# A change to a kernel

A Trainium2 kernel in raw Bass. Each change is traced through the code before it is run; then its result is given, and at the end why.

## The inputs

From the reference program:

~~~python
kernel_name = 'mk_macaron_d1_jaxref_r8_852e16'
~~~

The reference program's inputs, by name, type and shape:

~~~text
L0_attn_h: float32 [1, 2048, 256]
L0_attn_Wq: float32 [256, 256]
L0_attn_bq: float32 [256]
L0_attn_Wk: float32 [256, 256]
L0_attn_bk: float32 [256]
L0_attn_Wv: float32 [256, 256]
L0_attn_bv: float32 [256]
L0_attn_Wo: float32 [256, 256]
L0_attn_bo: float32 [256]
L0_ffn_gate_W_packed: int32 [2048, 128]
L0_ffn_gate_scales: float32 [2048, 8]
L0_ffn_up_W_packed: int32 [2048, 128]
L0_ffn_up_scales: float32 [2048, 8]
L0_ffn_down_W_packed: int32 [256, 1024]
L0_ffn_down_scales: float32 [256, 64]
~~~

## The kernel

This version passes the check below. Parts that the changes do not touch are left out, as marked.

~~~python
from contextlib import ExitStack
from itertools import count
import concourse.bass as bass
from concourse import mybir
F32 = mybir.dt.float32
F32R = mybir.dt.float32r
BF16 = mybir.dt.bfloat16
# ... lines 8 to 13 stand in the diff
P = 128
T, H, F = 2048, 256, 2048
NH = 16
HD = H // NH
EPS = 1e-5
TT = T // P
BT = 512
NB = T // BT
SUB = BT // P
PL = 2
NQ = F // P
GT = 4
NG = NQ // GT
BLK = 16
GELU_C, GELU_A = 0.7978845608028654, 0.044715
PASSES = ((0, 0), (0, 1), (1, 0))
MASKED = -1e30
CREDIT = 2
# ... lines 32 to 39 stand in the diff
PRING = 8
VW = 34
def build_program(nc, h, Wq, bq, Wk, bk, Wv, bv, Wo, bo, gW, gS, uW, uS, dW, dS, out):
    nc.disable_value_cache = True
    outer = ExitStack()
    def tensors(stack, phase):
        return lambda name, shape, dt: stack.enter_context(nc.sbuf_tensor(f"{phase}_{name}", shape, dt))
    with outer:
        sb = tensors(outer, "all")
        x = sb("x", [P, TT, H], F32)
        heads = sb("heads", [P, TT, H], F32)
        w_hi = sb("w_hi", [P, 3 * NG, PL, GT * P], F32R)
        w_lo = sb("w_lo", [P, 3 * NG, PL, GT * P], F32R)
        w_part = (w_hi, w_lo)
        ident = sb("ident", [P, P], F32)
        stats = sb("stats", [P, TT, 6], F32)
        mean_var = sb("mean_var", [P, TT, 2], F32)
        var_eps = sb("var_eps", [P, TT], F32)
# ... lines 58 to 65 stand in the diff
        def norm_stats(b):
            for i in range(SUB):
                t = b * SUB + i
                last = nc.vector.bn_stats(stats[:, bass.ds(t, 1), :].rearrange("p o c -> p (o c)"),
                                          x[:, bass.ds(t, 1), :].rearrange("p o c -> p (o c)"))
            return last
        def norm_vector(dve, s):
            for t in range(TT):
                last = nc.vector.bn_aggr(mean_var[:, t, :], stats[:, t, :])
# ... lines 75 to 97 left out
        def dequantise(s):
            with ExitStack() as st:
                tb = tensors(st, "dequant")
                codes = tb("codes", [P, 3 * NG, GT, P], I32)
                scales = tb("scales", [P, 2, NG, GT, P // BLK], F32)
                d_scales = tb("d_scales", [P, 2, F // 32], F32)
                identb = tb("identb", [P, P], BF16)
                byte = tb("byte", [P, 2, GT * P], BF16)
                wide = tb("wide", [P, 2, GT, P], F32)
# ... lines 107 to 113 stand in the diff
                    return w.rearrange("(c p two) j -> p c two j", p=P, two=2)
                with nc.Block() as block:
                    @block.sync
                    def _(sp):
                        for m, sc in ((0, gS), (1, uS)):
                            sp.dma_start(scales[:, m, :, :, :].rearrange("p g (c two) b -> p (g c) two b", two=2),
                                         rows(sc)).then_inc(s["scales"], 16)
                        sp.dma_start(d_scales[:, :, :], dS.rearrange("(hh p) b -> p hh b", p=P)).then_inc(s["scales"], 16)
# ... lines 122 to 129 left out
                        for t in range(0, TT, 4):
                            sp.dma_start(x[:, t:t + 4, :], h[0, t * P:(t + 4) * P, :].rearrange("(t p) c -> p t c", p=P)
                                         ).then_inc(s["x"], 16)
                        sp.wait_ge(s["x"], 16 * (TT // 4))
                    @block.gpsimd
                    def _(pool):
                        nc.gpsimd.memset(ident[:, :], 0.0).then_inc(s["ident"], 1)
                        pool.wait_ge(s["ident"], 1)
                        nc.gpsimd.affine_select(out=ident[:, :], in_=ident[:, :], compare_op=ALU.not_equal, fill=1.0,
# ... lines 139 to 147 stand in the diff
                            g, m = divmod(n, 3)
                            if n >= 2:
                                act.wait_ge(s["turned_s"], n - 1)
# ... lines 151 to 153 left out
                            if m < 2:
                                nc.scalar.activation(to, src.unsqueeze(3).broadcast_to([P, GT, P // BLK, BLK]),
                                                     ACT.Copy).then_inc(s["wide"], 2)
# ... lines 157 to 181 left out
                    def _(pe):
                        pe.wait_ge(s["ident"], 3)
                        for n in range(NGR):
# ... lines 185 to 187 left out
                            for i in range(GT):
                                last = nc.tensor.transpose(psum[:, n % 2, i * HALF:(i + 1) * HALF].bitcast(BF16),
                                                           byte[:, n % 2, i * P:(i + 1) * P], identb[:, :])
                            last.then_inc(s["turned_c"], 1)
                            pe.wait_ge(s["wide"], 2 * n + 2)
                            if n >= 2:
                                pe.wait_ge(s["weight"], n - 1)
                            for i in range(GT):
                                last = nc.tensor.transpose(psum[:, 2 + n % 2, i * P:(i + 1) * P], wide[:, n % 2, i, :],
                                                           ident[:, :])
# ... lines 198 to 226 stand in the diff
        def ffn(phase, s, store):
            with ExitStack() as st:
                tb = tensors(st, phase)
                xb = tb("xb", [P, SUB, H], F32)
                xt = tb("xt", [P, 2, 2, PL, BT], F32R)
                inner = tb("inner", [P, 2, 2, BT], F32R)
                arg = tb("arg", [P, 2, BT], F32)
                act_out = tb("act_out", [P, 2, BT], F32)
                ACC = 6
# ... lines 236 to 240 left out
                with nc.Block() as block:
# ... lines 242 to 247 left out
                            turn_tensor(xb, 4).then_inc(s["turned"], 1)
# ... lines 249 to 332 left out
                        def low_part(b, q):
                            u = q % 2
                            dve.wait_ge(s["inner_hi"], b * NQ + q + 1)
                            nc.vector.tensor_tensor(inner[:, 1, u, :], act_out[:, u, :], as_f32(inner[:, 0, u, :]),
                                                    ALU.subtract).then_inc(s["inner_lo"], 1)
# ... lines 338 to 384 left out
                        pool.sem_inc(s["turned"], 1)
                    @block.sync
                    def _(sp):
                        if store:
# ... lines 389 to 392 left out
                            sp.wait_ge(s["stored"], 16 * NB)
        def qkv(s):
            with ExitStack() as st:
                tb = tensors(st, "qkv")
                raw = tb("raw", [P, 3, 2, H], F32)
                wt = tb("wt", [P, 2, 3, PL, H], F32R)
                wfull = tb("wfull", [P, 3, PL, H], F32)
                bias = tb("bias", [P, 2, 2], F32)
                bias_v = tb("bias_v", [P, H], F32)
# ... lines 402 to 418 stand in the diff
                        for m, w in enumerate((Wq, Wk, Wv)):
                            sp.dma_start(raw[:, m, :, :], w.rearrange("(hh p) c -> p hh c", p=P)).then_inc(s["loaded"], 16)
                        for m, b_ in enumerate((bq, bk)):
# ... lines 422 to 452 stand in the diff
                        def turn(use):
                            pe.wait_ge(s["xb"], use + 1)
                            if not isinstance(use, int):
                                pe.wait_ge(s["xt_lo"], use)
                            turn_tensor(xb, 4).then_inc(s["turned"], 1)
                        def block_steps(b, k, following):
                            def rows_of_v(i):
                                pe.wait_ge(s["v"], b * SUB + i + 1)
                                n = 0
                                for pl in range(PL):
                                    for a, c in PASSES:
                                        last = nc.tensor.matmul(psum[:, 6 + i % 2, 0:H], xt[:, k, a, pl, i * P:(i + 1) * P],
                                                                wt[:, c, 2, pl, :], start=(n == 0), stop=(n == 5))
                                        n += 1
                                last.then_inc(s["v_sum"], 1)
# ... lines 468 to 474 stand in the diff
                                        last = nc.tensor.matmul(psum[:, u, :], wt[:, a, kind, pl, half * P:(half + 1) * P],
                                                                xt[:, k, c, pl, :], start=(n == 0), stop=(n == 5))
                                        n += 1
                                last.then_inc(s["unit"], 1)
# ... lines 479 to 483 left out
                        for m in range(3):
                            if m == 2:
                                pe.wait_ge(s["wfull"], 1)
                            for pl in range(PL):
                                for hh in range(2):
                                    last = nc.tensor.transpose(psum[:, 2 * (m % 2) + pl, hh * P:(hh + 1) * P],
                                                               raw[:, m, hh, pl::PL], ident[:, :])
                            last.then_inc(s["wt"], 1)
                        pe.wait_ge(s["wt_lo"], 3)
                        loop(nc.tensor, block_steps)
                    @block.scalar
                    def _(act):
# ... lines 496 to 516 stand in the diff
                        def split(use, k):
# ... lines 518 to 538 stand in the diff
                        for m in range(3):
                            dve.wait_ge(s["wfull"], m + 1)
                            nc.vector.tensor_copy(wt[:, 0, m, :, :], wfull[:, m, :, :]).then_inc(s["wt_hi"], 1)
                            dve.wait_ge(s["wt_hi"], m + 1)
                            nc.vector.tensor_tensor(wt[:, 1, m, :, :], wfull[:, m, :, :], as_f32(wt[:, 0, m, :, :]),
                                                    ALU.subtract).then_inc(s["wt_lo"], 1)
# ... lines 545 to 554 stand in the diff
            NG_A = len(groups)
            steps = [(g, kb) for g, (qt, _) in enumerate(groups) for kb in range(0, SUB * (qt + 1), 2)]
            NS = len(steps)
            begin = [next(d for d, e in enumerate(steps) if e[0] == g) for g in range(NG_A)] + [NS]
            chunks = [(g, i, c) for g, (qt, _) in enumerate(groups) for i in range(SUB) for c in range(qt + 1)]
            AHEAD = 3
            def chunk_steps():
                room = [4 if d < 14 else 3 if d < 48 else 2 for d in range(NS)]
                at, d = [], NS - 1
# ... lines 564 to 604 left out
                return turns, gathers
            turn_job, gather_job = job_numbers()
# ... lines 607 to 627 stand in the diff
                        def load(g):
                            qt, p = groups[g]
# ... lines 630 to 652 stand in the diff
                                if a == d and closed(e) is not None:
                                    max_row(closed(e))
                            if d == chunk_at[-1]:
                                max_row(NG_A - 1)
                            if d >= 1 and ended(d - 1) is not None and ended(d - 1) + SB < NG_A:
# ... lines 658 to 673 stand in the diff
                                for cols, r in ((pick[:, hd * HD:(hd + 1) * HD], row + first), (pick[:, 2 * HD + hd:2 * HD + hd + 1], row + den)):
                                    pool.wait_ge(s["made"], n)
                                    nc.gpsimd.affine_select(out=cols, in_=cols, compare_op=ALU.not_equal, fill=1.0, base=-r,
                                                            pattern=[[-1, cols.shape[1]]], channel_multiplier=1).then_inc(s["made"], 1)
                                    n += 1
                        nc.gpsimd.memset(vals[:, :, :, 0:1], 1.0).then_inc(s["made"], 1)
                        nc.gpsimd.memset(vals[:, :, :, VW - 1:VW], 1.0).then_inc(s["made"], 1)
                        def split_max(g):
# ... lines 682 to 690 stand in the diff
                            qt = groups[g][0]
                            kb += j // 2
                            at = first_query(qt, kb)
                            wide = 2 * P if (qt, kb) == (0, 1) else P
                            t = prob[:, (4 * d + j) % PRING, at:at + wide]
                            pool.wait_ge(s["exp"], 4 * d + j + 1)
                            nc.gpsimd.affine_select(out=t, in_=t, compare_op=ALU.is_ge, fill=0.0, base=P - wide,
                                                    pattern=[[1, wide]], channel_multiplier=-1).then_inc(s["masked"], 1)
# ... lines 699 to 706 left out
                    def _(pe):
# ... lines 708 to 713 left out
                        def score(d, j):
                            g, kb = steps[d]
                            qt, b = groups[g][0], g % SB
                            k, hd = divmod(j, 2)
                            at = first_query(qt, kb + k)
                            n = 4 * d + j
                            if kb == 0 and j == 0:
# ... lines 721 to 751 stand in the diff
                            qt, b = groups[g][0], g % SB
                            pe.wait_ge(s["exp"], 4 * d + 4)
                            done = sum(1 for e, _ in masks if e <= d)
                            if kb >= SUB * qt:
                                pe.wait_ge(s["masked"], done)
                            if kb == 0 and g:
                                pe.wait_ge(s["o_copied"], g)
                            for hd in range(2):
                                for k in range(2):
                                    at = first_query(qt, kb + k)
                                    r = 32 * (2 * hd + k)
                                    last = nc.tensor.matmul(psum[r:r + 32, O0, at:BT], vals[:, b, kb + k, 2 * hd:2 * hd + 32],
                                                            prob[:, (4 * d + 2 * k + hd) % PRING, at:BT], start=(kb == 0),
                                                            stop=(kb == SUB * (qt + 1) - 2), skip_group_check=True)
                            last.then_inc(s["weighted"], 1)
                        def gather(g):
                            pe.wait_ge(s["o_copied"], g + 1)
                            bank = m_bank()
                            for i in range(SUB):
# ... lines 771 to 788 stand in the diff
                                    turn_max(NG_A - 1)
                                if j == 2 and d >= 2 and ended(d - 2) is not None:
# ... lines 791 to 796 left out
                    def _(act):
                        def copy_out(g):
                            act.wait_ge(s["weighted"], begin[g + 1])
# ... lines 800 to 806 stand in the diff
                            for j in range(4):
                                at = first_query(groups[g][0], kb + j // 2)
# ... lines 809 to 815 stand in the diff
                    @block.vector
                    def _(dve):
                        jobs = count()
                        def m_bank():
                            n = next(jobs)
                            dve.wait_ge(s["m_full"], n + 1)
                            return M0 + 2 * (n % MSLOTS), n + 1
                        def maxima(e):
                            g, i, c = chunks[e]
                            qt = groups[g][0]
                            bank, n = m_bank()
                            cols = BT if c < qt else P * (i + 1)
                            nc.vector.tensor_reduce(part_max[:, g % 2, :, i, c], psum[:, bank:bank + 2, 0:cols], AX.X, ALU.max
                                                    ).then_inc(s["m_free"], 1)
                            if e in ends:
                                dve.wait_ge(s["m_free"], n)
                                if g >= 2:
                                    dve.wait_ge(s["max_parts"], g - 1)
                                nc.vector.tensor_reduce(row_max[:, g % 2], part_max[:, g % 2, :, :, 0:qt + 1], AX.X, ALU.max
                                                        ).then_inc(s["row_max"], 1)
                        def turn_max(g):
# ... lines 837 to 843 stand in the diff
                            got = psum[:, bank, 0:SUB * VW].rearrange("p (i c) -> p i c", c=VW)
                            if g:
                                dve.wait_ge(s["m_free"], gather_job[g - 1] + 1)
                            nc.vector.reciprocal(rden[:, :, :], got[:, :, 2 * HD:]).then_inc(s["rden"], 1)
                            dve.wait_ge(s["rden"], g + 1)
                            nc.vector.tensor_tensor(heads[:, qt * SUB:(qt + 1) * SUB, p * 2 * HD:(p + 1) * 2 * HD].rearrange(
                                                        "p i (a c) -> p i a c", c=HD),
# ... lines 851 to 858 stand in the diff
                                if closed(e) is not None:
                                    turn_max(closed(e))
                        for d in range(NS):
                            for j in range(4):
                                for e in chunks_of(d, j):
                                    maxima(e)
# ... lines 865 to 871 left out
        def project(s):
            with ExitStack() as st:
# ... lines 874 to 884 left out
                with nc.Block() as block:
# ... lines 886 to 902 left out
                            turn_tensor(xb, 4).then_inc(s["turned"], 1)
# ... lines 904 to 935 left out
                        act.sem_inc(s["turned"], 1)
# ... lines 937 to 942 left out
                    def _(dve):
# ... lines 944 to 957 left out
                        dve.sem_inc(s["added"], SUB)
                        split(0, 0)
                        dve.wait_ge(s["wfull"], 1)
                        nc.vector.tensor_copy(wt[:, 0, :, :], wfull[:, :, :]).then_inc(s["wt_hi"], 1)
                        dve.wait_ge(s["wt_hi"], 1)
                        nc.vector.tensor_tensor(wt[:, 1, :, :], wfull[:, :, :], as_f32(wt[:, 0, :, :]), ALU.subtract).then_inc(s["wt_lo"], 1)
                        loop(nc.vector, block_steps)
# ... lines 965 to 974 stand in the diff
        dequantise(named("dequant", W_SEMS))
        ffn("ffn1", named("ffn1", F_SEMS), False)
        qkv(named("qkv", Q_SEMS))
        attention(named("attn", A_SEMS))
# ... lines 979 to 998 left out
~~~

## The check

Each version is built for the chip and then run in the instruction-level simulator with its race detector on. The run must end, and the outputs must be finite and agree with the reference within bounds. A version can fail by a data race, a semaphore race, a deadlock, NaN or inf, wrong values, a read of memory that it has not written, or a refusal by the build. The simulator fills memory that was never written with NaN and refuses most reads of bytes that still belong to an earlier tile.

## Change 1, to the kernel above

~~~diff
--- before.py
+++ after.py
@@ -8,6 +8,7 @@
 I32 = mybir.dt.int32
 U8 = mybir.dt.uint8
 U16 = mybir.dt.uint16
+F16 = mybir.dt.float16
 ALU = mybir.AluOpType
 ACT = mybir.ActivationFunctionType
 AX = mybir.AxisListType
@@ -32,8 +33,11 @@
 START = -3e38
 NPAIR = NH // 2
 HALF = 64
-ROWS = 3 * HD
+NPART = 3
+Q_PARTS = (0, 0, 0, 1, 1, 2)
+K_PARTS = (0, 1, 2, 0, 1, 0)
 NKB = T // P
+KR = len(Q_PARTS) * HD
 SB = 4
 SBANKS = 3
 MSLOTS = 2
@@ -58,8 +62,7 @@
         deviation = sb("deviation", [P, TT], F32)
         rstd = sb("rstd", [P, TT], F32)
         psum = outer.enter_context(nc.psum_tensor("psum", [P, 8, BT], F32))
-        q_dram = nc.dram_tensor("q_stack", (NPAIR, P, T), F32, kind="Internal").ap()
-        k_dram = nc.dram_tensor("k_stack", (NPAIR, P, T), F32, kind="Internal").ap()
+        qk_dram = nc.dram_tensor("qk_parts", (2 * NPART, H, T), BF16, kind="Internal").ap()
         v_dram = nc.dram_tensor("v_rows", (NPAIR, P, NKB, 2 * HD), F32, kind="Internal").ap()
         def as_f32(ap):
             return ap.bitcast(F32)
@@ -107,7 +110,6 @@
                 turned = tb("turned", [P, 2, GT * P], U16)
                 mag = tb("mag", [P, 2, PL, GT * P], U16)
                 sign = tb("sign", [P, 2, PL, GT * P], U16)
-                low = tb("low", [P, 2, PL, GT * P], BF16)
                 weight = tb("weight", [P, 2, PL, GT * P], F32)
                 NGR = 3 * NG
                 def rows(w):
@@ -139,9 +141,6 @@
                                                 base=0, pattern=[[-1, P]], channel_multiplier=1).then_inc(s["ident"], 1)
                         pool.wait_ge(s["ident"], 2)
                         nc.gpsimd.tensor_copy(identb[:, :], ident[:, :]).then_inc(s["ident"], 1)
-                        for n in range(NGR):
-                            pool.wait_ge(s["w_hi"], n + 1)
-                            nc.gpsimd.tensor_tensor(w_lo[:, n], weight[:, n % 2], as_f32(w_hi[:, n]), ALU.subtract).then_inc(s["w_lo"], 1)
                     @block.scalar
                     def _(act):
                         def widen(n):
@@ -198,29 +197,28 @@
                             last.then_inc(s["turned_s"], 1)
                     @block.vector
                     def _(dve):
-                        def own(instruction, count):
-                            instruction.then_inc(s["step"], 1)
-                            dve.wait_ge(s["step"], count)
+                        def low_part(n):
+                            dve.wait_ge(s["w_hi"], n + 1)
+                            nc.vector.tensor_tensor(w_lo[:, n], weight[:, n % 2], as_f32(w_hi[:, n]), ALU.subtract).then_inc(s["w_lo"], 1)
                         for n in range(NGR):
-                            code, m, sg, lw = turned[:, n % 2, :], mag[:, n % 2], sign[:, n % 2], low[:, n % 2]
+                            code, m, sg = turned[:, n % 2, :], mag[:, n % 2], sign[:, n % 2]
                             dve.wait_ge(s["turned"], n + 1)
-                            nc.vector.tensor_scalar(m[:, 0, :], code, 0xF8, 6, ALU.bitwise_or, ALU.logical_shift_left)
+                            nc.vector.tensor_scalar(m[:, 0, :], code, 0x07, 9, ALU.bitwise_and, ALU.logical_shift_left)
                             nc.vector.tensor_scalar(sg[:, 0, :], code, 0x08, 12, ALU.bitwise_and, ALU.logical_shift_left)
-                            nc.vector.tensor_scalar(sg[:, 1, :], code, 0x80, 8, ALU.bitwise_and, ALU.logical_shift_left)
-                            own(nc.vector.tensor_scalar(m[:, 1, :], code, 0x70, 0xF80, ALU.bitwise_and, ALU.bitwise_or), 3 * n + 1)
-                            own(nc.vector.tensor_scalar(m[:, 1, :], m[:, 1, :], 2, None, ALU.logical_shift_left), 3 * n + 2)
-                            g8 = m.bitcast(BF16)
-                            own(nc.vector.tensor_scalar(lw, g8, 2.0, -0.25, ALU.mult, ALU.add), 3 * n + 3)
-                            nc.vector.tensor_tensor(g8, g8, lw, ALU.min).then_inc(s["value"], 1)
-                            dve.wait_ge(s["value"], 2 * n + 1)
+                            nc.vector.tensor_scalar(m[:, 1, :], code, 0x70, 5, ALU.bitwise_and, ALU.logical_shift_left)
+                            nc.vector.tensor_scalar(sg[:, 1, :], code, 0x80, 8, ALU.bitwise_and, ALU.logical_shift_left).then_inc(s["step"], 1)
+                            dve.wait_ge(s["step"], n + 1)
                             nc.vector.tensor_tensor(m, m, sg, ALU.bitwise_or).then_inc(s["value"], 1)
-                            dve.wait_ge(s["value"], 2 * n + 2)
+                            if n >= 1:
+                                low_part(n - 1)
+                            dve.wait_ge(s["value"], n + 1)
                             dve.wait_ge(s["turned_s"], n + 1)
                             if n >= 2:
                                 dve.wait_ge(s["w_lo"], n - 1)
-                            nc.vector.scalar_tensor_tensor(weight[:, n % 2], g8, 4.0,
+                            nc.vector.scalar_tensor_tensor(weight[:, n % 2], m.bitcast(F16), 2.0 ** 14,
                                                            psum[:, 2 + n % 2, :].unsqueeze(1).broadcast_to([P, PL, BT]),
                                                            ALU.mult, ALU.mult).then_inc(s["weight"], 1)
+                        low_part(NGR - 1)
                         dve.wait_ge(s["x"], 16 * NB)
                         for b in range(NB):
                             norm_stats(b)
@@ -402,17 +400,16 @@
                 xb = tb("xb", [P, SUB, H], F32)
                 xt = tb("xt", [P, 2, 2, PL, BT], F32R)
                 NU = 4
-                part_hi = tb("part_hi", [P, NU, BT], F32R)
-                part_lo = tb("part_lo", [P, NU, BT], F32R)
+                full = tb("full", [P, NU, BT], F32)
+                rest = tb("rest", [P, NU, BT], F32)
+                parts = tb("parts", [P, NU, NPART, BT], BF16)
                 rows_v = tb("rows_v", [P, SUB, H], F32)
-                minus = tb("minus", [P, BT], F32)
+                bias_q = tb("bias_q", [P, 2], F32)
+                SCALE = HD ** -0.5
                 def loop(engine, block_steps):
                     with engine.Fori(0, NB // 2) as it:
                         block_steps(it * 2, 0, it * 2 + 1)
                         block_steps(it * 2 + 1, 1, it * -2 + 2)
-                def stack_rows(dram, half, group, b):
-                    return dram[half * 4:half * 4 + 4, :, bass.ds(b * BT, BT)].rearrange(
-                        "r (h g d) t -> r h g d t", h=2, d=HD)[:, :, group]
                 with nc.Block() as block:
                     @block.sync
                     def _(sp):
@@ -422,31 +419,19 @@
                             sp.dma_start(bias[:, m, :], b_.rearrange("(hh p) -> p hh", p=P),
                                          allow_slow_non_contiguous=True).then_inc(s["loaded"], 16)
                         sp.dma_start(bias_v[:, :], bv.rearrange("(o c) -> o c", o=1).broadcast_to([P, H])).then_inc(s["loaded"], 16)
-                        sp.wait_ge(s["minus"], 1)
-                        for hd in range(2):
-                            for b in range(NB):
-                                sp.dma_start(k_dram[:, hd * HALF + ROWS:(hd + 1) * HALF, b * BT:(b + 1) * BT],
-                                             minus[:, :]).then_inc(s["minus_out"], 16)
                         def block_steps(b, k, following):
                             for u in range(NU):
                                 kind, half = divmod(u, 2)
-                                dram = (q_dram, k_dram)[kind]
-                                twice, once = (((0, 1), 2), ((0, 2), 1))[kind]
-                                sp.wait_ge(s["hi"], b * NU + u + 1)
-                                for group in twice:
-                                    sp.dma_start(stack_rows(dram, half, group, b), as_f32(part_hi[:, u, :])
-                                                 ).then_inc(s[f"part_out{u}"], 16)
-                                sp.wait_ge(s["lo"], b * NU + u + 1 + NU)
-                                sp.dma_start(stack_rows(dram, half, once, b), as_f32(part_lo[:, u, :])
-                                             ).then_inc(s[f"part_out{u}"], 16)
+                                sp.wait_ge(s["part_3"], b * NU + u + 1 + NU)
+                                sp.dma_start(qk_dram[NPART * kind:NPART * (kind + 1), half * P:(half + 1) * P, bass.ds(b * BT, BT)]
+                                             .rearrange("a p t -> p a t"), parts[:, u, :, :]).then_inc(s[f"part_out{u}"], 16)
                             sp.wait_ge(s["v"], (b + 1) * SUB + CREDIT)
                             for i in range(SUB):
                                 sp.dma_start(v_dram[:, :, bass.ds(b * SUB + i, 1), :].rearrange("r p o c -> p r (o c)"),
                                              rows_v[:, i, :].rearrange("p (r c) -> p r c", c=2 * HD)).then_inc(s[f"v_out{i}"], 16)
                         loop(nc.sync, block_steps)
-                        sp.wait_ge(s["minus_out"], 16 * 2 * NB)
                         for u in range(NU):
-                            sp.wait_ge(s[f"part_out{u}"], 48 + 48 * NB)
+                            sp.wait_ge(s[f"part_out{u}"], 16 + 16 * NB)
                             sp.wait_ge(s[f"v_out{u}"], 16 + 16 * NB)
                     @block.tensor
                     def _(pe):
@@ -468,7 +453,7 @@
                             pe.wait_ge(s["xt_lo"], b + 1)
                             for u in range(NU):
                                 kind, half = divmod(u, 2)
-                                pe.wait_ge(s["lo"], b * NU + u + 1)
+                                pe.wait_ge(s["full"], b * NU + u + 1)
                                 n = 0
                                 for pl in range(PL):
                                     for a, c in PASSES:
@@ -496,21 +481,39 @@
                         def split(use, k):
                             act.wait_ge(s["turned"], use + 2)
                             nc.scalar.activation(xt[:, k, 0, :, :], psum[:, 4:6, :], ACT.Copy).then_inc(s["xt_hi"], 1)
+                        def part(b, u, j):
+                            n = b * NU + u
+                            if j == 0:
+                                act.wait_ge(s["full"], n + 1 + NU)
+                                act.wait_ge(s[f"part_out{u}"], (b + 1) * 16)
+                            else:
+                                act.wait_ge(s["rest"], n + 1)
+                            nc.scalar.activation(parts[:, u, j, :], (full if j == 0 else rest)[:, u, :],
+                                                 ACT.Copy).then_inc(s[f"part_{j + 1}"], 1)
                         def block_steps(b, k, following):
                             for u in range(NU):
                                 kind, half = divmod(u, 2)
                                 act.wait_ge(s["unit"], b * NU + u + 1)
-                                act.wait_ge(s[f"part_out{u}"], (b + 1) * 48)
-                                nc.scalar.activation(part_hi[:, u, :], psum[:, u, :], ACT.Identity,
-                                                     bias=bias[:, kind, half:half + 1]).then_inc(s["hi"], 1)
+                                act.wait_ge(s["part_3"], b * NU + u + 1)
+                                nc.scalar.activation(full[:, u, :], psum[:, u, :], ACT.Identity,
+                                                     scale=SCALE if kind == 0 else 1.0,
+                                                     bias=bias_q[:, half:half + 1] if kind == 0 else bias[:, 1, half:half + 1]
+                                                     ).then_inc(s["full"], 1)
+                                part(b, u, 0)
                                 if u == 2:
                                     split(b + 1, 1 - k)
+                                if u:
+                                    part(b, u - 1, 1)
+                            part(b, NU - 1, 1)
                         norm_scalar(act, s)
                         split(0, 0)
                         act.wait_ge(s["loaded"], 96)
+                        nc.scalar.activation(bias_q[:, :], bias[:, 0, :], ACT.Copy, scale=SCALE).then_inc(s["bias_q"], 1)
                         for m in range(3):
                             act.wait_ge(s["wt"], m + 1)
                             nc.scalar.activation(wfull[:, m, :, :], psum[:, 2 * (m % 2):2 * (m % 2) + 2, 0:H], ACT.Copy).then_inc(s["wfull"], 1)
+                        act.wait_ge(s["bias_q"], 1)
+                        act.sem_inc(s["full"], NU)
                         loop(nc.scalar, block_steps)
                     @block.vector
                     def _(dve):
@@ -518,21 +521,28 @@
                             dve.wait_ge(s["xt_hi"], use + 1)
                             nc.vector.tensor_tensor(xt[:, k, 1, :, :], psum[:, 4:6, :], as_f32(xt[:, k, 0, :, :]),
                                                     ALU.subtract).then_inc(s["xt_lo"], 1)
+                        def lesser(b, u, j):
+                            n = b * NU + u
+                            dve.wait_ge(s[f"part_{j + 1}"], n + 1)
+                            if j == 0:
+                                nc.vector.tensor_tensor(rest[:, u, :], full[:, u, :], parts[:, u, 0, :], ALU.subtract).then_inc(s["rest"], 1)
+                            else:
+                                nc.vector.tensor_tensor(parts[:, u, 2, :], rest[:, u, :], parts[:, u, 1, :], ALU.subtract).then_inc(s["part_3"], 1)
                         def block_steps(b, k, following):
                             norm_block(dve, s, following, b + 1, xb)
                             for u in range(NU):
-                                kind, half = divmod(u, 2)
-                                dve.wait_ge(s["hi"], b * NU + u + 1)
-                                nc.vector.scalar_tensor_tensor(part_lo[:, u, :], psum[:, u, :], bias[:, kind, half:half + 1],
-                                                               as_f32(part_hi[:, u, :]), ALU.add, ALU.subtract).then_inc(s["lo"], 1)
+                                lesser(b, u, 0)
                                 dve.wait_ge(s["v_sum"], b * SUB + u + 1)
                                 dve.wait_ge(s[f"v_out{u}"], (b + 1) * 16)
                                 nc.vector.tensor_tensor(rows_v[:, u, :], psum[:, 6 + u % 2, 0:H], bias_v[:, :],
                                                         ALU.add).then_inc(s["v"], 1)
                                 if u == 2:
                                     split(b + 1, 1 - k)
+                                if u:
+                                    lesser(b, u - 1, 1)
+                            lesser(b, NU - 1, 1)
                         dve.sem_inc(s["v"], CREDIT)
-                        dve.sem_inc(s["lo"], NU)
+                        dve.sem_inc(s["part_3"], NU)
                         norm_vector(dve, s)
                         norm_block(dve, s, 0, 0, xb)
                         split(0, 0)
@@ -545,10 +555,9 @@
                         loop(nc.vector, block_steps)
                     @block.gpsimd
                     def _(pool):
-                        nc.gpsimd.memset(minus[:, :], -1.0).then_inc(s["minus"], 1)
                         pool.sem_inc(s["turned"], 1)
                         for u in range(NU):
-                            pool.sem_inc(s[f"part_out{u}"], 48)
+                            pool.sem_inc(s[f"part_out{u}"], 16)
                             pool.sem_inc(s[f"v_out{u}"], 16)
         def attention(s):
             groups = [(qt, p) for qt in range(NB) for p in range(NPAIR)]
@@ -607,21 +616,20 @@
             masks = [(d, j) for d, (g, kb) in enumerate(steps) if kb >= SUB * groups[g][0] for j in range(4)]
             with ExitStack() as st:
                 tb = tensors(st, "attn")
-                q_st = tb("q_st", [P, SB, BT], F32R)
-                k_st = tb("k_st", [P, SB, T], F32R)
+                q_st = tb("q_st", [P, SB, 2, BT], BF16)
+                k_st = tb("k_st", [P, SB, 2, T], BF16)
                 prob = tb("prob", [P, PRING, BT], F32)
                 vals = tb("vals", [P, SB, NKB, VW], F32)
                 o_sb = tb("o_sb", [P, 2, BT], F32)
                 pick = tb("pick", [P, VW], F32)
-                tri = tb("tri", [P, 2, 2, P], F32R)
+                tri = tb("tri", [P, P], BF16)
+                identb = tb("identb", [P, P], BF16)
                 part_max = tb("part_max", [P, 2, 2, SUB, NB], F32)
                 row_max = tb("row_max", [P, 2, 2, SUB], F32)
-                max_parts = tb("max_parts", [P, 2, 2, 2, SUB], F32R)
-                max_rows = tb("max_rows", [4 * SUB, 2, P], F32)
+                max_parts = tb("max_parts", [P, 2, 2, NPART, SUB], BF16)
+                max_rest = tb("max_rest", [P, 2, SUB], F32)
+                max_rows = tb("max_rows", [2 * NPART * SUB, 2, P], BF16)
                 rden = tb("rden", [P, SUB, 2], F32)
-                tri_made = prob[0:HALF, 0, :].rearrange("p (a h k) -> p a h k", a=2, h=2)
-                def head(hd, rows=ROWS):
-                    return slice(hd * HALF, hd * HALF + rows)
                 with nc.Block() as block:
                     @block.sync
                     def _(sp):
@@ -630,23 +638,25 @@
                             b = g % SB
                             if g >= SB:
                                 sp.wait_ge(s["weighted"], begin[g - SB + 1])
+                            keys = (qt + 1) * BT
                             for hd in range(2):
-                                sp.dma_start(as_f32(q_st[head(hd), b, :]), q_dram[p, head(hd), qt * BT:(qt + 1) * BT]
-                                             ).then_inc(s[f"stack{b}"], 16)
-                            keys = (qt + 1) * BT
-                            sp.dma_start(as_f32(k_st[:, b, 0:keys]), k_dram[p, :, 0:keys]).then_inc(s[f"stack{b}"], 16)
+                                rows = slice(p * 2 * HD + hd * HD, p * 2 * HD + (hd + 1) * HD)
+                                for j, n, part in ((0, 3, 0), (3, 2, 1), (5, 1, 2)):
+                                    sp.dma_start(q_st[j * HD:(j + n) * HD, b, hd, :],
+                                                 qk_dram[part, rows, qt * BT:keys].unsqueeze(0).broadcast_to([n, HD, BT])
+                                                 ).then_inc(s[f"stack{b}"], 16)
+                                for j, n in ((0, 3), (3, 2), (5, 1)):
+                                    sp.dma_start(k_st[j * HD:(j + n) * HD, b, hd, 0:keys], qk_dram[NPART:NPART + n, rows, 0:keys]
+                                                 ).then_inc(s[f"stack{b}"], 16)
                             sp.dma_start(vals[:, b, 0:SUB * (qt + 1), 1:1 + 2 * HD], v_dram[p, :, 0:SUB * (qt + 1), :]
                                          ).then_inc(s[f"stack{b}"], 16)
                         def max_row(g):
                             b = g % SB
                             sp.wait_ge(s["m_free"], turn_job[g] + 1)
                             for hd in range(2):
-                                sp.dma_start(as_f32(q_st[hd * HALF + ROWS:hd * HALF + ROWS + 2, b, :]),
-                                             max_rows[2 * SUB * hd:2 * SUB * (hd + 1), g % 2, :]).then_inc(s[f"max_in{b}"], 16)
-                        load(0)
-                        sp.wait_ge(s["tri"], 1)
-                        sp.dma_start(as_f32(tri[HALF:P]), as_f32(tri[0:HALF])).then_inc(s["tri_all"], 16)
-                        for g in range(1, SB):
+                                sp.dma_start(q_st[KR:KR + NPART, b, hd, :],
+                                             max_rows[NPART * SUB * hd:NPART * SUB * (hd + 1), g % 2, :]).then_inc(s[f"max_in{b}"], 16)
+                        for g in range(SB):
                             load(g)
                         for d in range(-1, NS):
                             for e, a in enumerate(chunk_at):
@@ -658,16 +668,16 @@
                                 load(ended(d - 1) + SB)
                     @block.gpsimd
                     def _(pool):
-                        nc.gpsimd.memset(tri_made[:, 0], MASKED).then_inc(s["made"], 1)
-                        nc.gpsimd.memset(tri_made[:, 1], 0.0).then_inc(s["made"], 1)
+                        nc.gpsimd.tensor_copy(identb[:, :], ident[:, :]).then_inc(s["made"], 1)
+                        nc.gpsimd.memset(tri[:, :], MASKED).then_inc(s["made"], 1)
                         pool.wait_ge(s["made"], 2)
-                        for h in range(2):
-                            nc.gpsimd.affine_select(out=tri_made[:, 0, h], in_=tri_made[:, 0, h], compare_op=ALU.is_ge, fill=0.0,
-                                                    base=h * HALF, pattern=[[-1, P]], channel_multiplier=1).then_inc(s["made"], 1)
-                            nc.gpsimd.affine_select(out=tri_made[:, 1, h], in_=tri_made[:, 1, h], compare_op=ALU.not_equal, fill=1.0,
-                                                    base=h * HALF + 1, pattern=[[-1, P]], channel_multiplier=1).then_inc(s["made"], 1)
+                        nc.gpsimd.affine_select(out=tri[:, :], in_=tri[:, :], compare_op=ALU.is_gt, fill=0.0, base=0,
+                                                pattern=[[-1, P]], channel_multiplier=1).then_inc(s["made"], 1)
+                        pool.wait_ge(s["made"], 3)
+                        nc.gpsimd.memset(k_st[KR:P, :, :, :], -1.0).then_inc(s["made"], 1)
+                        pool.wait_ge(s["made"], 4)
                         nc.gpsimd.memset(pick[:, :], 0.0).then_inc(s["made"], 1)
-                        n = 7
+                        n = 5
                         for hd, (first, den) in enumerate(((1, 0), (HD - 1, 2 * HD - 1))):
                             for k in range(2):
                                 row = 32 * (2 * hd + k)
@@ -682,9 +692,16 @@
                             pool.wait_ge(s["row_max"], g + 1)
                             if g >= 2:
                                 pool.wait_ge(s["m_free"], turn_job[g - 2] + 1)
-                            nc.gpsimd.tensor_copy(max_parts[:, g % 2, :, 0, :], row_max[:, g % 2]).then_inc(s["max_hi"], 1)
-                            pool.wait_ge(s["max_hi"], g + 1)
-                            nc.gpsimd.tensor_tensor(max_parts[:, g % 2, :, 1, :], row_max[:, g % 2], as_f32(max_parts[:, g % 2, :, 0, :]),
+                            if g >= 1:
+                                pool.wait_ge(s["max_parts"], g)
+                            nc.gpsimd.tensor_copy(max_parts[:, g % 2, :, 0, :], row_max[:, g % 2]).then_inc(s["max_step"], 1)
+                            pool.wait_ge(s["max_step"], 3 * g + 1)
+                            nc.gpsimd.tensor_tensor(max_rest[:, :, :], row_max[:, g % 2], max_parts[:, g % 2, :, 0, :],
+                                                    ALU.subtract).then_inc(s["max_step"], 1)
+                            pool.wait_ge(s["max_step"], 3 * g + 2)
+                            nc.gpsimd.tensor_copy(max_parts[:, g % 2, :, 1, :], max_rest[:, :, :]).then_inc(s["max_step"], 1)
+                            pool.wait_ge(s["max_step"], 3 * g + 3)
+                            nc.gpsimd.tensor_tensor(max_parts[:, g % 2, :, 2, :], max_rest[:, :, :], max_parts[:, g % 2, :, 1, :],
                                                     ALU.subtract).then_inc(s["max_parts"], 1)
                         def mask(d, j):
                             g, kb = steps[d]
@@ -721,31 +738,27 @@
                                 pe.wait_ge(s[f"max_in{b}"], 32 * (g // SB + 1))
                             if n >= SBANKS:
                                 pe.wait_ge(s["exp"], n - SBANKS + 1)
-                            rows = head(hd, ROWS + 2)
-                            nc.tensor.matmul(psum[:, S0 + n % SBANKS, at:BT], k_st[rows, b, (kb + k) * P:(kb + k + 1) * P],
-                                             q_st[rows, b, at:BT], start=True, stop=True).then_inc(s["scored"], 1)
-                        def maxima(e, hd):
+                            rows = slice(0, KR + NPART)
+                            nc.tensor.matmul(psum[:, S0 + n % SBANKS, at:BT], k_st[rows, b, hd, (kb + k) * P:(kb + k + 1) * P],
+                                             q_st[rows, b, hd, at:BT], start=True, stop=True).then_inc(s["scored"], 1)
+                        def maxima(e):
                             g, i, c = chunks[e]
                             qt, b = groups[g][0], g % SB
                             if i == 0 and c == 0:
-                                pe.wait_ge(s[f"stack{b}"], 64 * (g // SB + 1))
+                                pe.wait_ge(s[f"stack{b}"], 13 * 16 * (g // SB + 1))
                             bank = m_bank()
                             cols = BT if c < qt else P * (i + 1)
-                            for h in (hd, 1 - hd):
-                                last = nc.tensor.matmul(psum[:, bank + h, 0:cols], q_st[head(h), b, i * P:(i + 1) * P],
-                                                        k_st[head(h), b, c * BT:c * BT + cols], start=True, stop=(c < qt))
-                            if c == qt:
-                                for half in range(2):
-                                    for h in (hd, 1 - hd):
-                                        rows = head(h, HALF)
-                                        last = nc.tensor.matmul(psum[:, bank + h, cols - P:cols], tri[rows, 0, half, :],
-                                                                tri[rows, 1, half, :], start=False, stop=(half == 1))
+                            for h in range(2):
+                                last = nc.tensor.matmul(psum[:, bank + h, 0:cols], q_st[0:KR, b, h, i * P:(i + 1) * P],
+                                                        k_st[0:KR, b, h, c * BT:c * BT + cols], start=True, stop=(c < qt))
+                                if c == qt:
+                                    last = nc.tensor.matmul(psum[:, bank + h, cols - P:cols], tri[:, :], identb[:, :], start=False, stop=True)
                             last.then_inc(s["m_full"], 1)
                         def turn_max(g):
                             pe.wait_ge(s["max_parts"], g + 1)
                             bank = m_bank()
-                            nc.tensor.transpose(psum[0:4 * SUB, bank, 0:P],
-                                                as_f32(max_parts[:, g % 2, :, :, :]).rearrange("p a b c -> p (a b c)"), ident[:, :]
+                            nc.tensor.transpose(psum[0:2 * NPART * SUB, bank, 0:HALF].bitcast(BF16),
+                                                max_parts[:, g % 2, :, :, :].rearrange("p a b c -> p (a b c)"), identb[:, :]
                                                 ).then_inc(s["m_full"], 1)
                         def weigh(d):
                             g, kb = steps[d]
@@ -771,18 +784,18 @@
                                 last = nc.tensor.matmul(psum[:, bank, i * VW:(i + 1) * VW], o_sb[:, g % 2, i * P:(i + 1) * P], pick[:, :],
                                                         start=True, stop=True)
                             last.then_inc(s["m_full"], 1)
-                        pe.wait_ge(s["tri_all"], 16)
+                        pe.wait_ge(s["made"], 4)
                         for e, a in enumerate(chunk_at):
                             if a < 0:
-                                maxima(e, 0)
+                                maxima(e)
                                 if closed(e) is not None:
                                     turn_max(closed(e))
-                        pe.wait_ge(s["made"], 17)
+                        pe.wait_ge(s["made"], 15)
                         for d in range(NS):
                             for j in range(4):
                                 score(d, j)
                                 for e in chunks_of(d, j):
-                                    maxima(e, 1 - j % 2)
+                                    maxima(e)
                                     if closed(e) is not None:
                                         turn_max(closed(e))
                                 if j == 1 and d == chunk_at[-1] + 1:
@@ -800,7 +813,6 @@
                             if g >= 2:
                                 act.wait_ge(s["m_free"], gather_job[g - 2] + 1)
                             nc.scalar.activation(o_sb[:, g % 2, :], psum[:, O0, :], ACT.Copy).then_inc(s["o_copied"], 1)
-                        act.wait_ge(s["tri"], 1)
                         for d, (g, kb) in enumerate(steps):
                             if d >= 2:
                                 act.wait_ge(s["weighted"], d - 1)
@@ -809,7 +821,7 @@
                                 n = 4 * d + j
                                 act.wait_ge(s["scored"], n + 1)
                                 nc.scalar.activation(prob[:, n % PRING, at:BT], psum[:, S0 + n % SBANKS, at:BT],
-                                                     ACT.Exp, scale=HD ** -0.5).then_inc(s["exp"], 1)
+                                                     ACT.Exp).then_inc(s["exp"], 1)
                             if d >= 1 and ended(d - 1) is not None:
                                 copy_out(ended(d - 1))
                         copy_out(NG_A - 1)
@@ -837,7 +849,7 @@
                             bank, _ = m_bank()
                             if g >= 2:
                                 dve.wait_ge(s[f"max_in{(g - 2) % SB}"], 32 * ((g - 2) // SB + 1))
-                            nc.vector.tensor_copy(max_rows[:, g % 2, :], psum[0:4 * SUB, bank, 0:P]).then_inc(s["m_free"], 1)
+                            nc.vector.tensor_copy(max_rows[:, g % 2, :], psum[0:2 * NPART * SUB, bank, 0:HALF].bitcast(BF16)).then_inc(s["m_free"], 1)
                         def normalise(g):
                             qt, p = groups[g]
                             bank, _ = m_bank()
@@ -851,8 +863,6 @@
                                                     got[:, :, 0:2 * HD].rearrange("p i (a c) -> p i a c", c=HD),
                                                     rden[:, :, :].unsqueeze(3).broadcast_to([P, SUB, 2, HD]),
                                                     ALU.mult).then_inc(s["m_free"], 1)
-                        dve.wait_ge(s["made"], 6)
-                        nc.vector.tensor_copy(tri[0:HALF], tri_made).then_inc(s["tri"], 1)
                         for e, a in enumerate(chunk_at):
                             if a < 0:
                                 maxima(e)
@@ -965,10 +975,10 @@
         NORM = "aggr var std rstd xb "
         W_SEMS = "scales x ident turned_s wide turned_c byte turned weight w_hi w_lo step value " + " ".join(f"codes{n}" for n in range(3 * NG))
         F_SEMS = NORM + "turned gu product inner_lo down added xt_hi xt_lo tanh square cubic quadratic gelu inner_hi stored"
-        Q_SEMS = NORM + ("loaded wt wfull wt_hi wt_lo turned xt_hi xt_lo hi lo unit v_sum v minus minus_out "
+        Q_SEMS = NORM + ("loaded wt wfull wt_hi wt_lo turned xt_hi xt_lo full unit v_sum v bias_q part_1 part_2 part_3 rest "
                          "part_out0 part_out1 part_out2 part_out3 v_out0 v_out1 v_out2 v_out3")
-        A_SEMS = ("stack0 stack1 stack2 stack3 max_in0 max_in1 max_in2 max_in3 made tri tri_all scored exp masked weighted "
-                  "o_copied m_full m_free row_max max_hi max_parts rden")
+        A_SEMS = ("stack0 stack1 stack2 stack3 max_in0 max_in1 max_in2 max_in3 made scored exp masked weighted "
+                  "o_copied m_full m_free row_max max_step max_parts rden")
         O_SEMS = "xb loaded wt wfull wt_hi wt_lo turned ot_hi ot_lo summed added biased"
         def named(phase, names):
             return {n: outer.enter_context(nc.semaphore(f"{phase}_{n}")) for n in names.split()}
~~~

### Trace

1. Hunks in order.
 - Constants: `F16`, `NPART`, `Q_PARTS`, `K_PARTS`, `KR` = 6·16 = 96.
 - DRAM: `q_dram` and `k_dram` become `qk_dram` (6, 256, 2048) BF16.
 - Dequant: `low` goes, `w_lo` moves from Pool to Vector, decoding goes through FP16, `step` and `value` counts change.
 - qkv buffers: `full`, `rest`, `parts`, `bias_q`; `part_hi`, `part_lo`, `minus` go.
 - qkv queues: one store per unit; PE waits `full`; ACT gets `part`, DVE gets `lesser`; credits on `full`, `part_3`, `part_out`.
 - Attention: BF16 `q_st`, `k_st`, `tri`, `identb`, `max_parts`, `max_rows`, new `max_rest`; `stack` counts 13 DMAs; `made` renumbered; Exp loses its scale; `tri` waits go.
 - Semaphore names: Q gains six and loses four, A gains one and loses three. The total is unchanged.

2. Is the new decode right? Code bits 0-2 shifted by 9 land on FP16 bits 9-11. Code 1 is half of 2^-14, times 2^14 = 0.5. Code 2 gives 1, code 7 gives 6. The old form gave (0.1875·2-0.25)·4 = 0.5 for code 1. The high nibble `0x70 << 5` also lands on bits 9-11, and the signs on bit 15. Same values.

3. Dequant ordering. The four `tensor_scalar` writes have one increment, on the last. ScalarE and VectorE queues are strict FIFO, so `wait_ge(s["step"], n + 1)` covers all four. `value` rises once per trip and is waited at n+1. `low_part(n - 1)` waits `w_hi` ≥ n, which needs weight n-1, issued a trip earlier. At n=2 the `weight` write waits `w_lo` ≥ 1, given by `low_part(0)` in trip 1. At n=11 it waits 10, from `low_part(9)` in trip 10. `low_part(11)` closes the loop. Can ACT's `turned` writes outrun the reads? Those lines are left out; no printed wait outside this loop uses `step` or `value`.

4. qkv space in bytes. Outer: x and heads 32768, w_hi and w_lo 98304, ident 512, stats 384, mean_var 128, three small 192: 132288. qkv: xb 4096, xt 16384, full 8192, rest 8192, parts 12288, rows_v 4096, raw 6144, wt 12288, wfull 6144, bias_v 1024, bias 16, bias_q 8: 78872. The sum is 211160. The Trainium skill's SBUF page gives about 208 KiB usable, 212992. It fits with about 1,700 bytes left.

5. Slots in the split chain, unit u=0.
 - b=0: `full` write waits `part_3` ≥ 1, met by DVE's credit 4. `part` 0 waits `full` ≥ 5 (credit 4 plus its own write) and `part_out0` ≥ 16 (credit).
 - b=1: `full` waits `part_3` ≥ 5, which is 4 plus `lesser(0,0,1)`; that follows every reader of `full[0]` and `rest[0]`. `part` 0 waits `part_out0` ≥ 32, so the store of block 0 has landed.
 - b=3: waits are 13 and 64; SP's last wait is 16+16·4 = 80.
 DVE reads `rest` in `lesser` 1 after `part_2`, whose ACT instruction waited `rest`. Store waits `part_3` ≥ b·4+u+5, after all three parts. The chain is closed.

6. Can PE overwrite a unit bank too early? Only ACT reads it now. For b=1, u=0 PE waits `full` ≥ 5, ACT's read of block 0. The sequencer's credit could precede the `wfull` reads, but PE also waits `wt_lo` ≥ 3, behind `wfull` ≥ 3. `bias_q` is waited before the loop. Its scaling with `scale=SCALE` gives (x+b)/4 for q, matching the removed Exp scale.

7. Deadlock in qkv? ACT runs full(u), part 0(u), the split at u=2, then part 1(u-1). DVE runs lesser 0(u), v, the split at 2, then lesser 1(u-1). Part 1(0) needs rest(0), given in DVE's trip 0. ACT's split needs only PE's turn. DVE's split needs `xt_hi`, which precedes part 1(1). No cycle in the printed lines.

8. Loads. Per head three q DMAs and three k DMAs, times two is 12, plus `vals` is 13, matching `13 * 16`. q rows 0-47 take part 0, 48-79 part 1, 80-95 part 2; k rows take parts 0,1,2,0,1,0. These are the six products with index sum at most 2. Destination `[48, 512]` against source `[3, 16, 512]` has equal counts, and partition stays the leading dim. Old stores also split 128 partitions over r, h, d. `load(g)` for g ≥ 4 waits `weighted` of group g-4, after its scores.

9. The pool's `made`: identb 1, tri 2, affine 3, k_st 4, pick 5, eight selects 13, vals 15. Serial waits make 4 exact for PE: identb, tri and k_st rows 96-127 are ready. `tri[p,c]` is -1e30 where p > c, and with identb as moving operand it masks key n > query m. The PE wait 15 covers pick and vals. The removed ACT wait on `tri` protected `prob` slot 0 while it held `tri_made`; that use is gone.

10. Max rows. `max_parts` flattens to 2·3·4 = 24 rows, hd·12+part·4+i. The BF16 transpose writes 128 elements into 64 fp32 words of one bank, all even pairs, which the PSUM page allows. The DMA of 12 rows of 128 fills three rows of 512 in order. Score contracts rows 0-98, with k rows at -1, so it subtracts the max. Rows 96-98 are written before the read by `max_in` ≥ 32, two DMAs. k rows come from the memset.

11. `split_max`: for g=0 waits are 1, 2, 3; for g=1, 4, 5, 6. The single `max_rest` is guarded by `max_parts` ≥ g, after its last read. Two-slot `max_parts` waits `turn_job[g-2]`. `max_rows` waits `max_in` of g-2. All hold.

12. Legality: the changed PE operands in attention are BF16 pairs, the changed compute operands start at partition 0 or 96, Pool touches only SBUF, and DVE's narrow access to PSUM is a read. Attention's k_st is 32 KiB as before, so space hardly moves.

13. No fault remains in the printed lines. The riskiest new access is the reuse of `parts[:, u]` while its store is in flight, closed by `act.wait_ge(s[f"part_out{u}"], (b + 1) * 16)`. Residual doubt is the tight qkv space and the left-out ACT lines in dequant. The forecast is a pass.

Verdict before the run: it passes the check (chance of passing: 83 in 100).

### Result

The version passed the check. It also gave the right result on a Trainium2 chip.

## Why change 1 passed

A near version failed with a data race:

~~~text
RaceCondition: Serialization hazard (Pool instruction with Q7 core 6 writing SBUF partitions 96-111 then Pool instruction with Q7 core 0 writing SBUF partitions 96-111): the earlier instruction is Pool instruction #11 and engine Pool is only synchronized with Pool instructions through #10 when the current instruction issues; two Q7 cores both reading, or both writing, the same 16 SBUF partitions at the same time can corrupt data and hang the Pool engine (seen on trn2 hardware). Make the Pool engine wait for the earlier instruction's completion before it issues the current one.
Earlier instruction:
[cut]
~~~

From that version to this one:

~~~diff
--- before.py
+++ after.py
@@ -674,5 +674,7 @@
                         nc.gpsimd.affine_select(out=tri[:, :], in_=tri[:, :], compare_op=ALU.is_gt, fill=0.0, base=0,
                                                 pattern=[[-1, P]], channel_multiplier=1).then_inc(s["made"], 1)
+                        pool.wait_ge(s["made"], 3)
                         nc.gpsimd.memset(k_st[KR:P, :, :, :], -1.0).then_inc(s["made"], 1)
+                        pool.wait_ge(s["made"], 4)
                         nc.gpsimd.memset(pick[:, :], 0.0).then_inc(s["made"], 1)
                         n = 5
~~~

Pool's set-up in `attention` was easy to break. `affine_select` on `tri[:, :]` covers 128 partitions from 0, so Q7 core 6 serves 96-111. The `memset` of `k_st[KR:P, :, :, :]` starts at KR = 96, so cores are counted from there and core 0 serves 96-111. The buffers differ, yet two cores write the same 16 partitions. That Pool instructions do not hold the cores back from each other is in the Trainium skill's GPSIMD page. That two cores writing the same 16 partitions can corrupt or hang is in the message.

`pool.wait_ge(s["made"], 3)` makes the `affine_select` finish first. The near version lacked it. Its message has core 6 then core 0 on 96-111, with Pool synchronized only through #10. That fits likely the `tri` memset as #10, covered by the wait for 2, and the `affine_select` as #11. `pool.wait_ge(s["made"], 4)` guards the mirror case, core 0 of the `k_st` memset before core 6 of the `pick` memset. No run removes that wait alone (not run).

The `full`, `rest` and `parts` chain also counts out: `part` 0 waits `part_out` before it rewrites a part, and `part_3` rises only after all readers of `full` and `rest`.

The trace in hindsight. Step 5 closes the split chain, and its counts 5, 13, 64 and 80 hold. The space sum in step 4, 211160 bytes, also recounts, and the pass settles that doubt. The pass also answers, for this check, the doubt over the left-out dequant lines in steps 3 and 13. Step 9 came to the deciding waits, counted them right and used them only to show that `tri`, `identb` and the `k_st` rows are ready for PE. It did not ask which Q7 core serves 96-111 in two successive Pool writes to different buffers, so the nearest real risk was closed without being named.

To carry over. When a change adds a Pool instruction whose operand starts at a partition other than its neighbours' start, count the Q7 cores from each operand's start.
